# A change to a kernel

A Trainium2 kernel in raw Bass. Each change is traced through the code before it is run; then its result is given, and at the end why.

## The inputs

The reference program's inputs, by name, type and shape:

~~~text
x: float32 [64, 32, 128]
cond_1024: float32 [64, 128]
L0_cond_Wx: float32 [128, 128]
L0_cond_Wh: float32 [128, 128]
L0_cond_b: float32 [128]
L0_ffn_ws1: float32 [128, 128]
L0_ffn_bs1: float32 [128]
L0_ffn_ws2: float32 [128, 128]
L0_ffn_bs2: float32 [128]
L0_ffn_We1: float32 [31, 128, 128]
L0_ffn_Be1: float32 [31, 128]
L0_ffn_We2: float32 [31, 128, 128]
L0_ffn_Be2: float32 [31, 128]
L0_ffn_Wr: float32 [128, 31]
L0_ffn_br: float32 [31]
L1_cond_gate_w: float32 [384, 4]
L1_cond_gate_b: float32 [4]
L1_cond_time_w: float32 [128, 8]
L1_cond_time_b: float32 [8]
L1_cond_ew1: float32 [4, 128, 512]
L1_cond_eb1: float32 [4, 512]
L1_cond_ew2: float32 [4, 512, 128]
L1_cond_eb2: float32 [4, 128]
L1_cond_sw1: float32 [128, 512]
L1_cond_sb1: float32 [512]
L1_cond_sw2: float32 [512, 128]
L1_cond_sb2: float32 [128]
L1_ffn_gate_w: float32 [8, 128]
L1_ffn_w1: float32 [8, 128, 512]
L1_ffn_b1: float32 [8, 512]
L1_ffn_w2: float32 [8, 512, 128]
L1_ffn_b2: float32 [8, 128]
~~~

## The kernel

This version passes the check below. Parts that the changes do not touch are left out, as marked.

~~~python
from contextlib import ExitStack
import concourse.bass as bass
from concourse import mybir
ACT = mybir.ActivationFunctionType
ALU = mybir.AluOpType
AX = mybir.AxisListType.X
F32 = mybir.dt.float32
F32R = mybir.dt.float32r
BF16 = mybir.dt.bfloat16
I32 = mybir.dt.int32
U32 = mybir.dt.uint32
B, T, D = 64, 32, 128
NT = B * T
P = 128
# ... lines 15 to 18 left out
E0, K0 = 31, 3
N0 = E0 + 1
EC, KC = 4, 2
NC_ = EC + 1
EF, KF = 8, 2
FC = 4
H = FC * P
GW = 32
T_HEAD = T_WRIST = T // 3
# ... lines 28 to 30 left out
R_BC = R_B0 + N0
R_BF = R_BC + NC_ * FC
R_YC = R_BF + EF * FC
R_GF = R_YC + NC_
ROWS = R_GF + EF
# ... lines 36 to 39 left out
TR = 256
# ... lines 41 to 43 left out
NT0 = E0 + DYN0
ROWS0 = E0 * STR0 + TR
XR0 = 12
# ... lines 47 to 56 left out
SEEN = {0: (0, NT), 1: (0, NT), 2: None, 3: (T_HEAD * B, NT), 4: (0, NT)}
def y_bank(u):
    return (0, SQ)[u] if u < 2 else (u + 1) % 2
def columns(e, q):
    a, b = q * C0, (q + 1) * C0
    if e == 2:
        lo, hi = T_HEAD * B, (T_HEAD + T_WRIST) * B
        spans = [(a, min(b, lo)), (max(a, hi), b)]
    else:
        lo, hi = SEEN[e]
# ... lines 67 to 70 left out
UNITS = [(0, q, 0, C0) for q in ORDER]
# ... lines 72 to 75 left out
GROUPS = [(4 * q, 4, max(u for u in range(NU) if UNITS[u][1] == q)) for q in range(Q1 - 1)]
# ... lines 77 to 82 left out
def cast_by_vector(u, f):
    return f == FC - 1 and u % 2 == 0
N_CAST = [sum(cast_by_vector(u, f) for u in range(n // FC + 1) for f in range(FC if u < n // FC else n % FC + 1))
          for n in range(ITEMS)]
def adds_upto(u):
# ... lines 88 to 103 stand in the diff
    with ctx:
        TOP = 207 * KB
        base = (nc.sbuf_base + 63) // 64 * 64
        ctx.enter_context(nc.sbuf_tensor("arena", [P, TOP // 4], F32))
        def at(name, offset, shape, dt):
            return nc.alloc_sbuf_tensor_at(name, shape, dt, offset=base + offset)
        free = [190 * KB + 896]
        def sb(name, shape, dt):
            size = 1
            for n in shape[1:]:
                size *= n
            size *= 2 if dt == BF16 else 4
            t = at(name, free[0], shape, dt)
            free[0] += (size + 31) // 32 * 32
            assert free[0] <= TOP, (name, free[0])
            return t
        def sem(name):
# ... lines 121 to 140 stand in the diff
        wc1 = at("wc1", 64 * KB, [P, NC_, 2, H], F32R)
        wc2 = at("wc2", 84 * KB, [P, NC_, 2, H], F32R)
        rawc1 = at("rawc1", 64 * KB, [P, NC_, 2, H], F32)
        rawc2 = at("rawc2", 84 * KB, [P, NC_, 2, H], F32)
        b2diag = at("b2diag", 0, [P, TILES, D], F32)
        xtok = at("xtok", 114 * KB, [P, 2, 4, D], F32)
        hid0 = at("hid0", 109 * KB, [P, 3, C0], F32)
        yg0 = at("yg0", 129 * KB, [P, 3, C0], F32)
# ... lines 149 to 155 stand in the diff
        xr_b = at("xr_b", 24 * KB, [P, XR0 // 2, 2, D], F32)
        yr = at("yr", 167 * KB, [P, 4, 2, D], F32)
        hr = at("hr", 171 * KB, [P, 3, TR], F32)
        xs0 = at("xs0", 175 * KB, [P, 3, TR], F32)
        w1d0 = at("w1d0", 187 * KB, [P, 2, D], F32)
# ... lines 161 to 167 stand in the diff
        empty9 = at("empty9", 104 * KB, [P, S1, ROW], F32)
        nat = at("nat", 182 * KB, [P, TILES, D], F32)
        stage = at("stage", 182 * KB, [P, TILES, ROW], F32)
# ... lines 171 to 188 left out
        cols = sb("cols", [P, ROWS], F32)
# ... lines 190 to 255 left out
        cnt = sb("cnt", [P, EF], F32)
        below = sb("below", [P, P], BF16)
# ... lines 258 to 278 stand in the diff
        xd = nc.dram_tensor("xd", (ROWS0, D), F32, kind="Internal").ap()
        yd = nc.dram_tensor("yd", (NT0 * TR, D), F32, kind="Internal").ap()
        disp = nc.dram_tensor("disp", (RANKS * S1, ROW), F32, kind="Internal").ap()
        out2 = nc.dram_tensor("out2_d", (NT, D), F32, kind="Internal").ap()
        disp_rs = disp.rearrange("(r s) c -> r s c", s=S1)
        disp_k = disp.rearrange("(k p s) c -> k p (s c)", p=P, s=S1)
        out_rows = out.rearrange("b t d -> (b t) d")
# ... lines 286 to 296 left out
        s_g0a = [sem(f"s_g0a{p}") for p in range(2)]
        s_yst = [sem(f"s_yst{k}") for k in range(4)]
# ... lines 299 to 306 stand in the diff
        s_sum = sem("s_sum")
# ... lines 308 to 334 left out
        s_v = sem("s_v")
# ... lines 336 to 367 left out
        s_exc = sem("s_exc")
# ... lines 369 to 375 stand in the diff
        s_gatp = sem("s_gatp")
# ... lines 377 to 385 left out
        s_idx = sem("s_idx")
# ... lines 387 to 402 stand in the diff
        out_v = out.rearrange("b (i s) d -> s b i d", s=2)
        out2_v = out2.rearrange("(b i s) d -> s b i d", b=B, s=2)
# ... lines 405 to 411 left out
        def multi(row, engine, most):
            return nc.values_load_multi_w_load_instructions(
                row, engines=[engine], min_val=0, max_val=most,
                skip_runtime_bounds_check_because="the tables hold every value below its limit")[1]
        def dense_gate(n):
            k = n - J0
            if n < N_A:
                return g0a[:, k // NG0 % 2, k % NG0, :]
# ... lines 420 to 427 stand in the diff
            added(eng, NTAU - 1)
            for k in parts:
                eng.dma_start(o1[:, 4 * k:4 * k + 4, :], out_p[:, 4 * k:4 * k + 4, :]).then_inc(s_yst[k], 16)
# ... lines 431 to 448 stand in the diff
                for s in range(2):
# ... lines 450 to 500 left out
            def load0(t):
                at_row = (t * STR0 if t < E0 else first_of0[t - E0])
                rows_of = xd[at_row:at_row + TR, :] if t < E0 else xd[bass.ds(at_row, TR), :]
# ... lines 504 to 517 left out
            for t in range(NT0):
                store0(t)
                if t + XR0 < NT0:
                    sp.wait_ge(s_tr, t + 1)
# ... lines 522 to 530 left out
                                     (ew2[e - 1] if e else sw2).rearrange("(c p) f -> p c f", p=P)).then_inc(s_wc2, 16)
# ... lines 532 to 548 stand in the diff
                    sp.dma_start(out_v[s, :, 4 * q:4 * q + 4, :],
                                 xtok[64 * s:64 * s + 64, q % 2, :, :]).then_inc(s_base[q % 2], 16)
            for k in range(2):
                sp.wait_ge(s_base[k], 64)
# ... lines 553 to 578 stand in the diff
                for s in range(2):
# ... lines 580 to 597 stand in the diff
            sp.wait_ge(s_fin, 64)
        @block.gpsimd
        def _(pool):
            G = nc.gpsimd
            G.memset(ident[:], 0.0).then_inc(s_zero, 1)
# ... lines 603 to 605 left out
            for table in (lg0, take8, lgc, lgf, take8c, take8f):
                G.memset(table[:], NEG).then_inc(s_const, 1)
            G.memset(gates[:, :, E0:N0], 1.0).then_inc(s_const, 1)
            made = [0]
            def link(ins):
                made[0] += 1
                ins.then_inc(s_pk, 1)
                pool.wait_ge(s_pk, made[0])
            link(G.iota(ci[:], pattern=[[1, 32]], base=0, channel_multiplier=0))
# ... lines 615 to 621 stand in the diff
            link(G.memset(ones_b[:], 1.0))
            link(G.affine_select(out=below[:], in_=ones_b[:], compare_op=ALU.is_gt, fill=0.0, base=0,
# ... lines 624 to 628 left out
            G.memset(empty9[:, :, D:D + 1].bitcast(I32), AWAY).then_inc(s_away, 1)
            pool.wait_ge(s_xp, TILES)
            G.memset(zero0[:], 0.0).then_inc(s_away, 1)
# ... lines 632 to 666 left out
            for i in range(T0):
                for k in range(K0):
                    G.indirect_dma_start(
                        out=ygat[:, i, k, :], out_offset=None, in_=yd,
                        in_offset=bass.IndirectOffsetOnAxis(ap=idxy[:, i, k:k + 1].bitcast(U32), axis=0),
                        bounds_check=NT0 * TR - 1, oob_is_err=False).then_inc(s_gath[i // 4], 16)
# ... lines 673 to 688 left out
            def send(most, ready):
                n = sent
                while n < len(to_send) and n < sent + most and to_send[n][0] < ready:
                    g, i, k = to_send[n]
                    if n == 0:
                        pool.wait_ge(s_fill, 16 * (E0 + 1 + N_PIECE))
# ... lines 695 to 701 left out
            for u in range(NU):
                if u == Q1 + 1:
# ... lines 704 to 724 stand in the diff
        def _(act):
            A = nc.scalar
            act.dma_start(wx[:], Wx).then_inc(s_rnnw, 16)
            act.dma_start(rb_c[:], rb.unsqueeze(1)).then_inc(s_rnnw, 16)
            act.wait_ge(s_cond, 2)
            nc.scalar.activation(silu_e[:], cond2[:], ACT.Exp, scale=-1.0).then_inc(s_silue, 1)
            def route_exp(q, cut, n, shifts):
                act.wait_ge(s_shift, shifts)
                nc.scalar.activation(ex[:, cut, 0:n], g_r1[:, cut, 0:n], ACT.Exp).then_inc(s_ex, 1)
            act.wait_ge(s_rnnw, 64)
            for t in range(T):
                act.wait_ge(s_step, t + 1)
                A.activation(h_f[:, t * B:(t + 1) * B], ps[:, t % 2, 0:B], ACT.Tanh,
                             bias=rb_c[:, 0:1]).then_inc(s_h, 1)
# ... lines 739 to 743 left out
            def item0(n):
# ... lines 745 to 751 left out
                A.activation(hid0[:, n % 3, :], bank(z_bank(n)), ACT.Gelu,
                             bias=cols[:, R_B0 + e:R_B0 + e + 1]).then_inc(s_hid0, 1)
            for n in range(N_A):
                item0(n)
            def wc_high(k):
                w, raw, e = (wc1, rawc1, k) if k < NC_ else (wc2, rawc2, k - NC_)
# ... lines 758 to 762 left out
            for t in range(NT0):
                act.wait_ge(s_m1, t + 1)
                if t < E0:
                    bias = cols[:, R_B0 + 1 + t:R_B0 + 2 + t]
                else:
                    act.wait_ge(s_w1d0, 2 * (t - E0) + 2)
                    bias = b1d0[:, (t - E0) % 2:(t - E0) % 2 + 1]
# ... lines 770 to 783 left out
            def tokens_out(g):
                i, n, _ = GROUPS[g]
# ... lines 786 to 788 left out
            for u in range(NU):
                e, q, lo, hi = UNITS[u]
                for f in range(FC):
                    n = FC * u + f
                    src = bank(4 + n % 4)[:, lo:hi]
                    bias = cols[:, R_BC + e * FC + f:R_BC + e * FC + f + 1]
# ... lines 795 to 800 left out
                    if not cast_by_vector(u, f):
                        if n >= RING:
                            act.wait_ge(s_y, n - RING + 1)
                        A.activation(hid_hi[:, n % RING, lo:hi], src, ACT.Gelu_apprx_tanh,
                                     bias=bias).then_inc(s_hia, 1)
# ... lines 806 to 811 left out
                    if n in (22, 25, 28, 31):
# ... lines 813 to 816 left out
                        A.activation(xtok[:, k % 2, :, :], bank(3).rearrange("p (i d) -> p i d", d=D),
                                     ACT.Copy).then_inc(s_xte, 1)
                    if n == 16:
                        act.wait_ge(s_lac, 1)
                        A.activation(la[:], ps[:, 2, 0:EC], ACT.Copy).then_inc(s_la, 1)
                    if n == 18:
                        act.wait_ge(s_shc, 1)
                        A.activation(ex_c[:], sh_c[:], ACT.Exp).then_inc(s_exc, 1)
                    if n == 22:
                        act.wait_ge(s_gcp, 1)
                        A.activation(gc_T[:].rearrange("p e b -> p (e b)"), ps[:, 2, 64:64 + EC * B],
                                     ACT.Copy).then_inc(s_gcT, 1)
# ... lines 829 to 833 left out
            A.activation(gat[:], stage[:, :, D + 1:ROW], ACT.Exp).then_inc(s_gexp, 1)
            for k in range(4):
# ... lines 836 to 885 stand in the diff
            chain = [0]
            def link(ins):
                chain[0] += 1
                ins.then_inc(s_v, 1)
                dve.wait_ge(s_v, chain[0])
# ... lines 891 to 901 left out
            V.tensor_tensor(silu2[:], cond2[:], silu_e[:], ALU.mult).then_inc(s_silu, 1)
# ... lines 903 to 1196 left out
            def evac(u):
                e, q, a, b = UNITS[u]
                bias = cols[:, R_YC + e:R_YC + e + 1]
                dve.wait_ge(s_y, FC * u + FC)
                if e == 0:
                    V.tensor_scalar(c_f[:, q * C0:(q + 1) * C0], bank(y_bank(u)), bias, None, ALU.add).then_inc(s_ev, 1)
# ... lines 1203 to 1205 left out
                V.scalar_tensor_tensor(yg[:, u % 2, a:b].rearrange("p (t b) -> p t b", b=B),
                                       bank(y_bank(u))[:, a:b].rearrange("p (t b) -> p t b", b=B), bias,
                                       gc_T[:, e - 1, :].unsqueeze(1).broadcast_to([P, (b - a) // B, B]),
                                       ALU.add, ALU.mult).then_inc(s_ev, 1)
            def own_add(u):
                _, q, a, b = UNITS[u]
                dve.wait_ge(s_ev, u + 1)
                add = V.tensor_tensor(c_f[:, q * C0 + a:q * C0 + b], c_f[:, q * C0 + a:q * C0 + b],
                                      yg[:, u % 2, a:b], ALU.add)
                if u in ENDS:
# ... lines 1216 to 1233 stand in the diff
                link(V.tensor_copy(lgf[:, 0:nt, 0:EF],
                                   ps[:, 2, 320:320 + nt * EF].rearrange("p (i e) -> p i e", e=EF)))
                for i in range(nt):
                    V.max(top8f[:, i, :], lgf[:, i, 0:EF]).then_inc(s_v, 1)
                    chain[0] += 1
                dve.wait_ge(s_v, chain[0])
                link(V.tensor_copy(take8f[:, 0:nt, 0:KF], top8f[:, 0:nt, 0:KF]))
                for i in range(nt):
                    V.match_replace(left_f[:, i, :], take8f[:, i, :], lgf[:, i, :], TAKEN).then_inc(s_v, 1)
                    chain[0] += 1
                dve.wait_ge(s_v, chain[0])
                V.tensor_tensor(taken_f[:, i0:i0 + nt, :], left_f[:, 0:nt, 0:EF], lgf[:, 0:nt, 0:EF],
                                ALU.not_equal).then_inc(s_tk, 1)
                V.tensor_tensor(stage[:, i0:i0 + nt, D + 1:ROW], lgf[:, 0:nt, 0:EF],
                                top8f[:, 0:nt, 0:1].broadcast_to([P, nt, EF]), ALU.subtract).then_inc(s_row, 1)
            def route1_places(g):
                i0, nt, _ = GROUPS[g]
# ... lines 1251 to 1256 left out
                V.tensor_reduce(pick[:, 0:nt, 0], slotv[:, 0:nt, :], AX, ALU.max).then_inc(s_v, 1)
                V.tensor_reduce(pick[:, 0:nt, 1], slotv[:, 0:nt, :], AX, ALU.add).then_inc(s_v, 1)
                chain[0] += 2
                dve.wait_ge(s_v, chain[0])
                link(V.tensor_tensor(pick[:, 0:nt, 1], pick[:, 0:nt, 1], pick[:, 0:nt, 0], ALU.subtract))
                V.tensor_scalar(idx[:, i0:i0 + nt, :], pick[:, 0:nt, :], -1.0, None, ALU.add).then_inc(s_idx, 1)
                link(V.tensor_tensor(cnt[:], cnt[:], ranks[:, nt, :], ALU.add))
                V.scalar_tensor_tensor(run9[:], ranks[:, nt, :], float(S1), run9[:],
# ... lines 1265 to 1273 stand in the diff
                link(V.tensor_tensor(t_past[:], cf[0:1, 0:DYN].unsqueeze(2).broadcast_to([1, DYN, EF]),
                                     t_end[:].unsqueeze(1).broadcast_to([1, DYN, EF]), ALU.is_ge))
                link(V.tensor_reduce(t_e[:], t_past[:], AX, ALU.add))
# ... lines 1277 to 1283 stand in the diff
                dve.wait_ge(s_gexp, 1)
                link(V.tensor_reduce(gsum[:], gat[:], AX, ALU.add))
                link(V.reciprocal(grec[:], gsum[:]))
                link(V.tensor_tensor(gat[:], gat[:], taken_f[:], ALU.mult))
                V.tensor_tensor(gat[:], gat[:], grec[:].unsqueeze(2).broadcast_to([P, TILES, EF]),
# ... lines 1289 to 1296 stand in the diff
                    n = FC * u + f
                    if cast_by_vector(u, f):
# ... lines 1299 to 1301 left out
                    lo(n, a, b)
                    if f == FC - 1 and u:
# ... lines 1304 to 1311 stand in the diff
                        x1(2)
                        x1_lo(2)
# ... lines 1314 to 1333 left out
            route1_top(NG - 1)
# ... lines 1335 to 1395 stand in the diff
        def _(pe):
            M = nc.tensor
            def mm3(o, wts, src, start=True, stop=True):
                (wa, wb), (va, vb) = wts, src
                M.matmul(o, wa, va, start=start, stop=False, skip_group_check=True)
                M.matmul(o, wa, vb, start=False, stop=False, skip_group_check=True)
                return M.matmul(o, wb, va, start=False, stop=stop, skip_group_check=True)
            def x_tile(i):
# ... lines 1404 to 1407 left out
                M.transpose(ps[:, 4 + i % 2, 0:P], nat[:, i, :], ident[:]).then_inc(s_xp, 1)
# ... lines 1409 to 1412 left out
            M.transpose(ps[:, 6, 0:B], cond_n[:], ident[0:B, 0:B]).then_inc(s_condp, 1)
# ... lines 1414 to 1445 left out
            def ranks0(q):
# ... lines 1447 to 1451 left out
                M.matmul(to[:, 0:4, :], below[:], taken[:, 4 * q:4 * q + 4, 0:E0], start=True, stop=False,
                         skip_group_check=True)
# ... lines 1454 to 1614 left out
            def tokens(g):
                i0, nt, _ = GROUPS[g]
# ... lines 1617 to 1630 left out
            def ranks(g):
                i0, nt, _ = GROUPS[g]
# ... lines 1633 to 1693 left out
            M.transpose(ps[:, 2, 128:256], gat[:].rearrange("p i e -> p (i e)"), ident[:]).then_inc(s_gatp, 1)
            pe.wait_ge(s_b2, 16 * TILES)
            pe.wait_ge(s_gatT, 1)
            for k in range(4):
# ... lines 1698 to 1743 stand in the diff
            _, expert_of = nc.values_load_multi_w_load_instructions(
                tab[0:1, 1, 0:DYN], engines=[mybir.EngineType.PE], min_val=0, max_val=EF - 1,
# ... lines 1746 to 1755 stand in the diff
_INS = ['x', 'cond_1024', 'L0_cond_Wx', 'L0_cond_Wh', 'L0_cond_b', 'L0_ffn_ws1', 'L0_ffn_bs1', 'L0_ffn_ws2',
# ... lines 1757 to 1775 left out
~~~

## The check

Each version is built for the chip and then run in the instruction-level simulator with its race detector on. The run must end, and the outputs must be finite and agree with the reference within bounds. A version can fail by a data race, a semaphore race, a deadlock, NaN or inf, wrong values, a read of memory that it has not written, or a refusal by the build. The simulator fills memory that was never written with NaN and refuses most reads of bytes that still belong to an earlier tile.

## Change 1, to the kernel above

~~~diff
--- before.py
+++ after.py
@@ -88,16 +88,18 @@
     return sum(1 for a in ADDS if a <= u)
 S1 = EF + 1
 ROW = D + 1 + EF
-TS = 256
+TS = 128
 STATIC = EF
 DYN = NT * KF // TS - 1
 NTAU = STATIC + DYN
+NPAIR = (NTAU + 1) // 2
 RANKS = NT
+M1 = RANKS // TS - 1
 N_PIECE = RANKS // P
 AWAY = 1 << 20
 XR = 16
 KB = 1024
-WR = 4
+W1 = 4
 def build(nc, x, cond, Wx, Wh, rb, ws1, bs1, ws2, bs2, We1, Be1, We2, Be2, Wr, br,
           cgw, cgb, ctw, ctb, ew1, eb1, ew2, eb2, sw1, sb1, sw2, sb2, fgw, fw1, fb1, fw2, fb2, out):
     ctx = ExitStack()
@@ -121,20 +123,17 @@
             return ctx.enter_context(nc.semaphore(name))
         x_f = at("x_f", 0, [P, NT], F32)
         xrow_a = at("xrow_a", 96 * KB, [P, XR, 2, ROW], F32)
-        xrow_b = at("xrow_b", 8 * KB, [P, NTAU - XR, 2, ROW], F32)
+        xrow_b = at("xrow_b", 8 * KB, [P, NPAIR - XR, 2, ROW], F32)
         h_f = at("h_f", 8 * KB, [P, NT], F32)
         c_f = at("c_f", 8 * KB, [P, NT], F32)
-        w1d = at("w1d", 74 * KB, [P, 2, 2, H], F32R)
+        w1d = at("w1d", 74 * KB, [P, W1, H], F32)
         in_hi = at("in_hi", 16 * KB, [P, NT], F32R)
         in_lo = at("in_lo", 24 * KB, [P, NT], F32R)
-        hid2h = at("hid2h", 16 * KB, [P, FC, TS], F32R)
-        hid2l = at("hid2l", 20 * KB, [P, FC, TS], F32R)
-        xs_hl = at("xs_hl", 24 * KB, [P, 3, 2, TS], F32R)
+        xs1 = at("xs1", 24 * KB, [P, 3, 2 * TS], F32)
+        hid1 = at("hid1", 118 * KB, [P, 3, FC, 2 * TS], F32)
         raw1 = at("raw1", 135 * KB, [P, N0, D], F32)
         raw2 = at("raw2", 151 * KB, [P, N0, D], F32)
-        wf2 = at("wf2", 32 * KB, [P, EF, FC, 2, P], F32R)
-        rawf_a = at("rawf_a", 64 * KB, [P, 2, H], F32)
-        rawf_b = at("rawf_b", 84 * KB, [P, 2, H], F32)
+        wf2 = at("wf2", 32 * KB, [P, EF, FC, P], F32)
         yg = at("yg", 109 * KB, [P, 2, C0], F32)
         g0a = at("g0a", 64 * KB, [P, 2, NG0, C0], F32)
         g0c = at("g0c", 32 * KB, [P, 2, 2, C0], F32)
@@ -149,7 +148,7 @@
         hid = at("hid", 118 * KB, [P, 4, C0], F32)
         hid_hi = at("hid_hi", 126 * KB, [P, RING, C0], F32R)
         hid_lo = at("hid_lo", 138 * KB, [P, RING, C0], F32R)
-        wf1 = at("wf1", 150 * KB, [P, EF, 2, H], F32R)
+        wf1 = at("wf1", 150 * KB, [P, EF, H], F32)
         gates_T = at("gates_T", 167 * KB, [GW, NT], F32)
         stage0 = at("stage0", 84 * KB, [P, T0, D], F32)
         xr_a = at("xr_a", 16 * KB, [P, XR0 // 2, 2, D], F32)
@@ -161,7 +160,6 @@
         zero0 = at("zero0", 189 * KB, [P, 2, D], F32)
         ygat = at("ygat", 168 * KB, [P, T0, K0, D], F32)
         ysb = at("ysb", 82 * KB, [P, 3, 2, D], F32)
-        bsb = at("bsb", 85 * KB, [P, 2, 2, D], F32)
         o2 = at("o2", 88 * KB, [P, TILES, D], F32)
         obias = at("obias", 88 * KB, [P, TILES, D], F32)
         o1 = at("o1", 16 * KB, [P, TILES, D], F32)
@@ -258,21 +256,22 @@
         ones_b = sb("ones_b", [P, P], BF16)
         ci = sb("ci", [P, 32], I32)
         cf = sb("cf", [P, 32], F32)
-        kk = sb("kk", [P, EF - 1], F32)
+        kk = sb("kk", [P, M1], F32)
         upto = sb("upto", [P, EF, EF], F32)
+        t_more = at("t_more", 48 * KB, [1, EF, M1], F32)
         t_cmp = sb("t_cmp", [1, EF, EF], F32)
         t_m = sb("t_m", [1, EF], F32)
         t_end = sb("t_end", [1, EF], F32)
-        t_past = sb("t_past", [1, DYN, EF], F32)
-        t_pm = sb("t_pm", [1, DYN, EF], F32)
+        t_past = at("t_past", 49 * KB, [1, DYN, EF], F32)
+        t_pm = at("t_pm", 50 * KB, [1, DYN, EF], F32)
         t_e = sb("t_e", [1, DYN], F32)
         t_off = sb("t_off", [1, DYN], F32)
-        tab = sb("tab", [1, 2, 16], I32)
+        tab = sb("tab", [1, 2, 32], I32)
         exf = sb("exf", [P, 4, 2, EF], F32)
         ssum_f = sb("ssum_f", [P, 2], F32)
         rsum_f = sb("rsum_f", [P, 2], F32)
         g_f = sb("g_f", [P, 4, 2], F32)
-        b1d = sb("b1d", [P, 2, FC], F32)
+        b1d = sb("b1d", [P, W1, FC], F32)
         ps = ctx.enter_context(nc.psum_tensor("ps", [P, 8, 512], F32))
         bank = lambda n: ps[:, n, :]
         gt_d = nc.dram_tensor("gt_d", (GW, C0), F32, kind="Internal").ap()
@@ -299,8 +298,10 @@
         s_fill = sem("s_fill")
         s_base = [sem(f"s_base{p}") for p in range(2)]
         s_disp = sem("s_disp")
-        s_ld = [sem(f"s_ld{k}") for k in range(NTAU)]
-        s_w1d = [sem(f"s_w1d{k}") for k in range(2)]
+        s_ld = [sem(f"s_ld{k}") for k in range(NPAIR)]
+        s_w1d = [sem(f"s_w1d{k}") for k in range(W1)]
+        s_wf1 = sem("s_wf1")
+        s_wf2 = sem("s_wf2")
         s_sa = [sem(f"s_sa{k}") for k in range(2)]
         s_gath = s_sa + [s_disp]
         s_o2 = sem("s_o2")
@@ -369,7 +370,6 @@
         s_gc = sem("s_gc")
         s_gcp = sem("s_gcp")
         s_gcT = sem("s_gcT")
-        s_wfl = sem("s_wfl")
         s_b2z = sem("s_b2z")
         s_gexp = sem("s_gexp")
         s_gat = sem("s_gat")
@@ -387,16 +387,13 @@
         s_run = sem("s_run")
         s_tab = sem("s_tab")
         s_tr = sem("s_tr")
-        s_xhi = sem("s_xhi")
         s_xlo = sem("s_xlo")
         s_m1 = sem("s_m1")
         s_ra = sem("s_ra")
         s_rb = sem("s_rb")
-        s_hl = sem("s_hl")
         s_exf = sem("s_exf")
         s_g = sem("s_g")
         s_m2 = sem("s_m2")
-        s_bs = sem("s_bs")
         s_yev = sem("s_yev")
         block = ctx.enter_context(nc.Block())
         x_v = x.rearrange("b (i s) d -> s b i d", s=2)
@@ -420,8 +417,14 @@
             return g0c[:, (k - NA) // 2 % 2, (k - NA) % 2, :]
         def by_act(n):
             return n + 1 - N_CAST[n]
-        def added(eng, t):
-            eng.wait_ge(s_sa[t % 2], 16 * 4 * K0 + 32 * (t // 2 + 1))
+        def added(eng, h):
+            eng.wait_ge(s_sa[h % 2], 16 * 4 * K0 + 16 * (h // 2 + 1))
+        def two(t):
+            return [(a, 2 * t + a) for a in range(2) if 2 * t + a < NTAU]
+        def rows_in(t):
+            return 16 if 2 * t < STATIC else 16 * len(two(t))
+        def loaded(t):
+            return rows_in(t) + (16 * (NT0 // XR0) if t < XR0 else 0)
         def xrow(t):
             return xrow_a[:, t, :, :] if t < XR else xrow_b[:, t - XR, :, :]
         def merge(eng, parts):
@@ -431,18 +434,12 @@
             for k in parts:
                 eng.wait_ge(s_sum, k + 1)
                 eng.dma_start(out_p[:, 4 * k:4 * k + 4, :], o1[:, 4 * k:4 * k + 4, :]).then_inc(s_fin, 16)
-        def hid_at(t, f):
-            return hid[:, 2 * (t % 2) + f // 2, TS * (f % 2):TS * (f % 2) + TS]
-        def hid_pair(t, h):
-            return hid[:, 2 * (t % 2) + h, :]
-        def split_at(t, f, hi):
-            if t % 3 == 2:
-                return (hid2h if hi else hid2l)[:, f, :]
-            return (hid_hi if hi else hid_lo)[:, 2 * (t % 3) + f // 2, TS * (f % 2):TS * (f % 2) + TS]
-        def split_pair(t, h, hi):
-            if t % 3 == 2:
-                return (hid2h if hi else hid2l)[:, 2 * h:2 * h + 2, :].rearrange("p a b -> p (a b)")
-            return (hid_hi if hi else hid_lo)[:, 2 * (t % 3) + h, :]
+        def hid_at(t, f, a):
+            return hid1[:, t % 3, f, TS * a:TS * a + TS]
+        def first_at(t, f, a):
+            return bank(2 + 2 * (t % 2) + f // 2)[:, 2 * TS * (f % 2) + TS * a:2 * TS * (f % 2) + TS * a + TS]
+        def out_at(t, a):
+            return bank(6 + a)[:, P * (t % 2):P * (t % 2) + P]
         @block.sync
         def _(sp):
             def quarter(q):
@@ -532,17 +529,10 @@
             for k in range(2, (E0 - NA + 1) // 2):
                 sp.wait_ge(s_hg0, NA + 2 * k - 2)
                 gates_c(k)
-            def wf_load(k):
-                e, layer = k // 2, k % 2
-                dst = (rawf_a, rawf_b)[k % WR // 2][:, k % 2, :]
-                if layer == 0:
-                    sp.dma_start(dst, fw1[e]).then_inc(s_yst[k % WR], 16)
-                else:
-                    sp.dma_start(dst.rearrange("p (c f) -> p c f", f=P),
-                                 fw2[e].rearrange("(c p) f -> p c f", p=P)).then_inc(s_yst[k % WR], 16)
             sp.wait_ge(s_y, 4 * FC)
-            for k in range(WR):
-                wf_load(k)
+            sp.dma_start(wf1[:], fw1.rearrange("e k f -> k e f")).then_inc(s_wf1, 16)
+            for e in range(EF):
+                sp.dma_start(wf2[:, e, :, :], fw2[e].rearrange("(c p) f -> p c f", p=P)).then_inc(s_wf2, 16)
             for q in range(Q1):
                 sp.wait_ge(s_xte, q + 1)
                 for s in range(2):
@@ -553,26 +543,26 @@
             sp.wait_ge(s_b2z, 1)
             for i in range(TILES):
                 sp.dma_start(b2diag[i * EF:(i + 1) * EF, i, :], fb2).then_inc(s_b2, 16)
-            for k in range(WR, 2 * EF):
-                sp.wait_ge(s_wfl, k - WR + 1)
-                wf_load(k)
             def load(t):
-                rows_of = disp_rs[0:TS, t, :] if t < STATIC else disp[bass.ds(first_of[t - STATIC], TS, step=S1), :]
-                sp.dma_start(xrow(t), rows_of.rearrange("(a p) c -> p a c", p=P)).then_inc(s_ld[t], 16)
-            def weights(t):
-                j = t - STATIC
+                if 2 * t < STATIC:
+                    sp.dma_start(xrow(t), disp_rs[0:TS, 2 * t:2 * t + 2, :]).then_inc(s_ld[t], 16)
+                    return
+                for a, h in two(t):
+                    sp.dma_start(xrow(t)[:, a, :], disp[bass.ds(first_of[h - STATIC], TS, step=S1), :]
+                                 ).then_inc(s_ld[t], 16)
+            def weights(j):
                 e = expert_of[j]
-                if j >= 2:
-                    sp.wait_ge(s_m1, NT0 + 2 * (t - 2) + 2)
-                    sp.wait_ge(s_rb, t - 1)
+                t = (STATIC + j) // 2
+                if j >= W1:
+                    sp.wait_ge(s_m1, NT0 + 2 * (t - W1 // 2) + 2)
+                    sp.wait_ge(s_rb, t - W1 // 2 + 1)
                 else:
-                    sp.wait_ge(s_wfl, 2 * EF)
-                sp.dma_start(w1d[:, j % 2, :, :].bitcast(F32),
-                             wf1[:, bass.ds(e, 1), :, :].rearrange("p o a b -> p (o a) b").bitcast(F32)
-                             ).then_inc(s_w1d[j % 2], 16)
-                sp.dma_start(b1d[:, j % 2, :], cols[:, bass.ds(e * FC + R_BF, FC)]).then_inc(s_w1d[j % 2], 16)
+                    sp.wait_ge(s_wf1, 16)
+                sp.dma_start(w1d[:, j % W1, :], wf1[:, bass.ds(e, 1), :].rearrange("p o f -> p (o f)")
+                             ).then_inc(s_w1d[j % W1], 16)
+                sp.dma_start(b1d[:, j % W1, :], cols[:, bass.ds(e * FC + R_BF, FC)]).then_inc(s_w1d[j % W1], 16)
             sp.wait_ge(s_disp, 16 * (T0 * K0 + 4 * K0 + TILES * KF))
-            for t in range(STATIC):
+            for t in range(STATIC // 2):
                 load(t)
             for k in range(4):
                 sp.wait_ge(s_ob, k + 1)
@@ -580,18 +570,15 @@
                     sp.dma_start(out2_v[s, :, 4 * k:4 * k + 4, :],
                                  obias[64 * s:64 * s + 64, 4 * k:4 * k + 4, :]).then_inc(s_base2, 16)
             sp.wait_ge(s_tab, 5)
-            _, first_of = nc.values_load_multi_w_load_instructions(
-                tab[0:1, 0, 0:DYN], engines=[mybir.EngineType.SP], min_val=0, max_val=(RANKS - TS) * S1 + EF,
-                skip_runtime_bounds_check_because="tables() holds every value below its limit")
-            _, expert_of = nc.values_load_multi_w_load_instructions(
-                tab[0:1, 1, 0:DYN], engines=[mybir.EngineType.SP], min_val=0, max_val=EF - 1,
-                skip_runtime_bounds_check_because="tables() holds every value below its limit")
-            weights(STATIC)
-            weights(STATIC + 1)
-            for t in range(STATIC, NTAU):
+            expert_of = multi(tab[0:1, 1, 0:W1], mybir.EngineType.SP, EF - 1)
+            for j in range(W1):
+                weights(j)
+            first_of = multi(tab[0:1, 0, 0:DYN], mybir.EngineType.SP, (RANKS - TS) * S1 + EF)
+            for t in range(STATIC // 2, NPAIR):
                 load(t)
-            for t in range(STATIC + 2, NTAU):
-                weights(t)
+            expert_of += multi(tab[0:1, 1, W1:DYN], mybir.EngineType.SP, EF - 1)
+            for j in range(W1, DYN):
+                weights(j)
             added(sp, NTAU - 2)
             sp.dma_start(o2[:], out2.rearrange("(p r) d -> p r d", r=TILES)).then_inc(s_o2, 16)
             merge(sp, (0, 2))
@@ -615,7 +602,7 @@
             link(G.tensor_copy(cf[:], ci[:]))
             link(G.tensor_copy(run9[:], cf[:, 1:EF + 1]))
             link(G.memset(cnt[:], 0.0))
-            link(G.tensor_scalar(kk[:], cf[:, 1:EF], float(TS), None, ALU.mult))
+            link(G.tensor_scalar(kk[:], cf[:, 1:M1 + 1], float(TS), None, ALU.mult))
             link(G.memset(upto[:], 1.0))
             link(G.affine_select(out=upto[:], in_=upto[:], compare_op=ALU.is_ge, fill=0.0, base=0,
                                  pattern=[[1, EF], [-1, EF]], channel_multiplier=0))
@@ -704,21 +691,20 @@
                     biases()
                 sent = send(2 if u < NU - 4 else 3, sum(1 for g in range(NG) if ENDS[g] + 4 <= u))
             sent = send(len(to_send), NG)
-            for t in range(NTAU):
-                pool.wait_ge(s_yev, 2 * t + 2)
-                if t == 0:
+            for h in range(NTAU):
+                pool.wait_ge(s_yev, h + 1)
+                if h == 0:
                     for k in range(2):
                         pool.wait_ge(s_base[k], 64)
-                if t == 1:
+                if h == 1:
                     pool.wait_ge(s_base2, 16 * 8)
-                if t >= 2:
-                    added(pool, t - 2)
-                for a in range(2):
-                    G.indirect_dma_start(
-                        out=(out_rows, out2)[t % 2],
-                        out_offset=bass.IndirectOffsetOnAxis(ap=xrow(t)[:, a, D:D + 1].bitcast(U32), axis=0),
-                        in_=ysb[:, t % 3, a, :], in_offset=None, bounds_check=NT - 1, oob_is_err=False,
-                        compute_op=ALU.add).then_inc(s_sa[t % 2], 16)
+                if h >= 2:
+                    added(pool, h - 2)
+                G.indirect_dma_start(
+                    out=(out_rows, out2)[h % 2],
+                    out_offset=bass.IndirectOffsetOnAxis(ap=xrow(h // 2)[:, h % 2, D:D + 1].bitcast(U32), axis=0),
+                    in_=ysb[:, h // 2 % 3, h % 2, :], in_offset=None, bounds_check=NT - 1, oob_is_err=False,
+                    compute_op=ALU.add).then_inc(s_sa[h % 2], 16)
             added(pool, NTAU - 1)
             added(pool, NTAU - 2)
         @block.scalar
@@ -836,50 +822,33 @@
                 act.wait_ge(s_obp, k + 1)
                 A.activation(obias[:, 4 * k:4 * k + 4, :].rearrange("p i d -> p (i d)"), bank(4 + k),
                              ACT.Copy).then_inc(s_ob, 1)
-            def split_x(t):
-                act.wait_ge(s_tr, NT0 + t + 1)
-                if t >= 3:
-                    act.wait_ge(s_m1, NT0 + 2 * (t - 3) + 2)
-                A.activation(xs_hl[:, t % 3, 0, :], bank(t % 2)[:, 0:TS], ACT.Copy).then_inc(s_xhi, 1)
             def exps(t):
+                act.wait_ge(s_ld[t], loaded(t))
                 if t >= 4:
-                    act.wait_ge(s_g, t - 3)
-                A.activation(exf[:, t % 4, :, :], xrow(t)[:, :, D + 1:ROW], ACT.Exp).then_inc(s_exf, 1)
+                    act.wait_ge(s_g, 2 * (t - 3))
+                n = len(two(t))
+                A.activation(exf[:, t % 4, 0:n, :], xrow(t)[:, 0:n, D + 1:ROW], ACT.Exp).then_inc(s_exf, 1)
             for t in range(2):
-                split_x(t)
                 exps(t)
-            for t in range(NTAU + 2):
-                if t >= 2:
-                    k = t - 2
-                    act.wait_ge(s_g, k + 1)
-                    for a in range(2):
-                        act.wait_ge(s_m2, 2 * k + a + 1)
-                        if k >= 2:
-                            act.wait_ge(s_yev, 2 * (k - 2) + a + 1)
-                        A.activation(bsb[:, k % 2, a, :], bank(6 + a)[:, P:2 * P], ACT.Copy,
-                                     scale=g_f[:, k % 4, a:a + 1]).then_inc(s_bs, 1)
-                if t < NTAU:
-                    if t >= 2:
-                        act.wait_ge(s_hl, t - 1)
-                    for h in range(2):
-                        act.wait_ge(s_m1, NT0 + 2 * t + h + 1)
-                        if t >= STATIC and h == 0:
-                            act.wait_ge(s_w1d[(t - STATIC) % 2], 32 * ((t - STATIC) // 2 + 1))
-                        for to_hi in range(1 + h):
-                            if to_hi and t >= 3:
-                                act.wait_ge(s_m2, 2 * (t - 3) + 2)
-                            for f in (2 * h, 2 * h + 1):
-                                if t < STATIC:
-                                    bias = cols[:, R_BF + t * FC + f:R_BF + t * FC + f + 1]
-                                else:
-                                    bias = b1d[:, (t - STATIC) % 2, f:f + 1]
-                                op = A.activation(split_at(t, f, True) if to_hi else hid_at(t, f),
-                                                  bank(2 + 2 * (t % 2) + h)[:, TS * (f % 2):TS * (f % 2) + TS],
-                                                  ACT.Relu, bias=bias)
-                        op.then_inc((s_ra, s_rb)[h], 1)
-                        if h == 0 and t + 2 < NTAU:
-                            split_x(t + 2)
-                            exps(t + 2)
+            for t in range(NPAIR):
+                for f in range(FC):
+                    if f % 2 == 0:
+                        act.wait_ge(s_m1, NT0 + 2 * t + f // 2 + 1)
+                    if t >= 3 and f == 0:
+                        act.wait_ge(s_m2, 2 * (t - 3) + 2)
+                    for a, h in two(t):
+                        if h < STATIC:
+                            bias = cols[:, R_BF + h * FC + f:R_BF + h * FC + f + 1]
+                        else:
+                            j = h - STATIC
+                            if f == 0:
+                                act.wait_ge(s_w1d[j % W1], 32 * (j // W1 + 1))
+                            bias = b1d[:, j % W1, f:f + 1]
+                        op = A.activation(hid_at(t, f, a), first_at(t, f, a), ACT.Relu, bias=bias)
+                    if f % 2:
+                        op.then_inc((s_ra, s_rb)[f // 2], 1)
+                    if f == 1 and t + 2 < NPAIR:
+                        exps(t + 2)
             merge(act, (1, 3))
         @block.vector
         def _(dve):
@@ -1216,18 +1185,6 @@
                     add.then_inc(s_c, 1)
                 else:
                     link(add)
-            def wf_split(k):
-                e, layer = k // 2, k % 2
-                raw = (rawf_a, rawf_b)[k % WR // 2][:, k % 2, :]
-                hi, low = wf1[:, e, 0, :], wf1[:, e, 1, :]
-                if layer == 1:
-                    raw = raw.rearrange("p (c f) -> p c f", f=P)
-                    hi, low = wf2[:, e, :, 0, :], wf2[:, e, :, 1, :]
-                dve.wait_ge(s_yst[k % WR], 16 * (NT0 // 4 + k // WR + 1))
-                if k == 2 * (EF - 2):
-                    dve.wait_ge(s_fill, 16 * (E0 + 1 + N_PIECE))
-                link(V.tensor_copy(hi, raw))
-                V.tensor_tensor(low, raw, hi.bitcast(F32), ALU.subtract).then_inc(s_wfl, 1)
             def route1_top(g):
                 i0, nt, _ = GROUPS[g]
                 dve.wait_ge(s_lgf, g + 1)
@@ -1265,9 +1222,9 @@
                                        ALU.mult, ALU.add).then_inc(s_run, 1)
                 dve.wait_ge(s_run, SQ + g + 1)
             def tables():
-                link(V.tensor_tensor(t_cmp[:, :, 0:EF - 1], cnt[0:1, :].unsqueeze(2).broadcast_to([1, EF, EF - 1]),
-                                     kk[0:1, :].unsqueeze(1).broadcast_to([1, EF, EF - 1]), ALU.is_gt))
-                link(V.tensor_reduce(t_m[:], t_cmp[:, :, 0:EF - 1], AX, ALU.add))
+                link(V.tensor_tensor(t_more[:], cnt[0:1, :].unsqueeze(2).broadcast_to([1, EF, M1]),
+                                     kk[0:1, :].unsqueeze(1).broadcast_to([1, EF, M1]), ALU.is_gt))
+                link(V.tensor_reduce(t_m[:], t_more[:], AX, ALU.add))
                 link(V.tensor_tensor(t_cmp[:], upto[0:1, :, :], t_m[:].unsqueeze(1).broadcast_to([1, EF, EF]),
                                      ALU.mult))
                 link(V.tensor_reduce(t_end[:], t_cmp[:], AX, ALU.add))
@@ -1277,7 +1234,7 @@
                 link(V.tensor_tensor(t_pm[:], t_past[:], t_m[:].unsqueeze(1).broadcast_to([1, DYN, EF]), ALU.mult))
                 link(V.tensor_reduce(t_off[:], t_pm[:], AX, ALU.add))
                 link(V.tensor_tensor(t_off[:], cf[0:1, 1:DYN + 1], t_off[:], ALU.subtract))
-                link(V.tensor_scalar(t_off[:], t_off[:], float(RANKS // TS - 1), float(TS * S1), ALU.min, ALU.mult))
+                link(V.tensor_scalar(t_off[:], t_off[:], float(M1), float(TS * S1), ALU.min, ALU.mult))
                 V.tensor_tensor(tab[:, 0, 0:DYN], t_off[:], t_e[:], ALU.add).then_inc(s_tab, 1)
                 V.tensor_scalar(tab[:, 1, 0:DYN], t_e[:], float(EF - 1), None, ALU.min).then_inc(s_tab, 1)
             def gates_of_tokens():
@@ -1289,8 +1246,6 @@
                                 ALU.mult).then_inc(s_gat, 1)
                 dve.wait_ge(s_gatp, 1)
                 V.tensor_copy(gatT[:], ps[:, 2, 128:256]).then_inc(s_gatT, 1)
-            EARLY = 10
-            FIRST_WF = 6
             for u in range(NU):
                 e, q, a, b = UNITS[u]
                 for f in range(FC):
@@ -1304,8 +1259,6 @@
                         evac(u - 1)
                         if u - 1 >= Q1:
                             own_add(u - 1)
-                    if f == 1 and FIRST_WF <= u < FIRST_WF + EARLY:
-                        wf_split(u - FIRST_WF)
                     if n in (3, 4):
                         combine(1, n - 3)
                     if n == 5:
@@ -1335,61 +1288,45 @@
             route1_places(NG - 1)
             gates_of_tokens()
             tables()
-            for k in range(EARLY, 2 * EF):
-                wf_split(k)
             dve.wait_ge(s_tab, 5)
             _, expert_of = nc.values_load_multi_w_load_instructions(
                 tab[0:1, 1, 0:DYN], engines=[mybir.EngineType.DVE], min_val=0, max_val=EF - 1,
                 skip_runtime_bounds_check_because="tables() holds every value below its limit")
-            def split_x(t):
-                dve.wait_ge(s_xhi, t + 1)
-                V.tensor_tensor(xs_hl[:, t % 3, 1, :], bank(t % 2)[:, 0:TS], xs_hl[:, t % 3, 0, :].bitcast(F32),
-                                ALU.subtract).then_inc(s_xlo, 1)
+            def x_rows(t):
+                n = len(two(t)) * TS
+                dve.wait_ge(s_tr, NT0 + t + 1)
+                if t >= 3:
+                    dve.wait_ge(s_m1, NT0 + 2 * (t - 3) + 2)
+                V.tensor_copy(xs1[:, t % 3, 0:n], bank(t % 2)[:, 0:n]).then_inc(s_xlo, 1)
             def gate_f(t):
+                n = len(two(t))
                 dve.wait_ge(s_exf, t + 1)
-                if t >= STATIC:
-                    j = t - STATIC
-                    e = bass.ds(expert_of[j], 1)
-                else:
-                    e = slice(t, t + 1)
-                link(V.tensor_reduce(ssum_f[:], exf[:, t % 4, :, :], AX, ALU.add))
-                link(V.reciprocal(rsum_f[:], ssum_f[:]))
+                link(V.tensor_reduce(ssum_f[:, 0:n], exf[:, t % 4, 0:n, :], AX, ALU.add))
+                link(V.reciprocal(rsum_f[:, 0:n], ssum_f[:, 0:n]))
                 if t >= 4:
                     dve.wait_ge(s_yev, 2 * (t - 4) + 2)
-                V.tensor_tensor(g_f[:, t % 4, :].unsqueeze(2), exf[:, t % 4, :, e], rsum_f[:].unsqueeze(2),
-                                ALU.mult).then_inc(s_g, 1)
+                for a, h in two(t):
+                    e = slice(h, h + 1) if h < STATIC else bass.ds(expert_of[h - STATIC], 1)
+                    V.tensor_tensor(g_f[:, t % 4, a:a + 1], exf[:, t % 4, a, e], rsum_f[:, a:a + 1],
+                                    ALU.mult).then_inc(s_g, 1)
+                dve.wait_ge(s_g, 2 * t + n)
             for t in range(2):
-                split_x(t)
-            for t in range(NTAU + 2):
+                x_rows(t)
+            for t in range(NPAIR + 2):
                 if t >= 2:
-                    k = t - 2
-                    for a in range(2):
-                        dve.wait_ge(s_bs, 2 * k + a + 1)
-                        if k >= 3 and a == 0:
-                            added(dve, k - 3)
-                        V.scalar_tensor_tensor(ysb[:, k % 3, a, :], bank(6 + a)[:, 0:P], g_f[:, k % 4, a:a + 1],
-                                               bsb[:, k % 2, a, :], ALU.mult, ALU.add).then_inc(s_yev, 1)
-                if t < NTAU:
-                    for h in range(2):
-                        if h == 0:
-                            dve.wait_ge(s_ra, t + 1)
-                            if t >= 3:
-                                dve.wait_ge(s_m2, 2 * (t - 3) + 2)
-                            V.tensor_copy(split_pair(t, 0, True), hid_pair(t, 0)).then_inc(s_v, 1)
-                            chain[0] += 1
-                            dve.wait_ge(s_v, chain[0])
-                        else:
-                            dve.wait_ge(s_rb, t + 1)
-                        op = V.tensor_tensor(split_pair(t, h, False), hid_pair(t, h),
-                                             split_pair(t, h, True).bitcast(F32), ALU.subtract)
-                        if h == 0:
-                            if t + 2 < NTAU:
-                                split_x(t + 2)
-                            gate_f(t)
-                    op.then_inc(s_hl, 1)
+                    for a, h in two(t - 2):
+                        dve.wait_ge(s_m2, h + 1)
+                        if h >= 6:
+                            added(dve, h - 6)
+                        V.tensor_scalar(ysb[:, (t - 2) % 3, a, :], out_at(t - 2, a), g_f[:, (t - 2) % 4, a:a + 1],
+                                        None, ALU.mult).then_inc(s_yev, 1)
+                if t + 2 < NPAIR:
+                    x_rows(t + 2)
+                if t < NPAIR:
+                    gate_f(t)
             dve.wait_ge(s_o2, 16)
             for k in range(4):
-                dve.wait_ge(s_yst[k], 16 * (NT0 // 4 + 2 * EF // WR + 1))
+                dve.wait_ge(s_yst[k], 16 * (NT0 // 4 + 1))
                 V.tensor_tensor(o1[:, 4 * k:4 * k + 4, :], o1[:, 4 * k:4 * k + 4, :], o2[:, 4 * k:4 * k + 4, :],
                                 ALU.add).then_inc(s_sum, 1)
         @block.tensor
@@ -1698,46 +1635,40 @@
                 M.matmul(bank(4 + k), gatT[:], b2diag[:, 4 * k:4 * k + 4, :].rearrange("p i d -> p (i d)"),
                          start=True, stop=True).then_inc(s_obp, 1)
             def turn(t):
-                pe.wait_ge(s_ld[t], 16 + (16 * (NT0 // XR0) if t < XR0 else 0))
+                pe.wait_ge(s_ld[t], loaded(t))
                 if t >= 2:
                     pe.wait_ge(s_xlo, NT0 + t - 1)
-                for a in range(2):
+                for a, _ in two(t):
                     op = M.transpose(bank(t % 2)[:, a * P:(a + 1) * P], xrow(t)[:, a, 0:D], ident[:])
                 op.then_inc(s_tr, 1)
             def first(t):
                 pe.wait_ge(s_xlo, NT0 + t + 1)
-                if t < STATIC:
-                    pe.wait_ge(s_wfl, 2 * t + 1)
-                else:
-                    pe.wait_ge(s_w1d[(t - STATIC) % 2], 32 * ((t - STATIC) // 2 + 1))
-                for h in range(2):
+                pe.wait_ge(s_wf1, 16)
+                for _, h in two(t):
+                    if h >= STATIC:
+                        j = h - STATIC
+                        pe.wait_ge(s_w1d[j % W1], 32 * (j // W1 + 1))
+                for f in range(FC):
+                    if t >= 2 and f % 2 == 0:
+                        pe.wait_ge((s_ra, s_rb)[f // 2], t - 1)
+                    for a, h in two(t):
+                        wts = wf1[:, h, :] if h < STATIC else w1d[:, (h - STATIC) % W1, :]
+                        op = M.matmul(first_at(t, f, a), wts[:, f * P:(f + 1) * P],
+                                      xs1[:, t % 3, a * TS:(a + 1) * TS], start=True, stop=True, skip_group_check=True)
+                    if f % 2:
+                        op.then_inc(s_m1, 1)
+            def out_of(t):
+                pe.wait_ge(s_wf2, 16 * EF)
+                for a, h in two(t):
+                    e = slice(h, h + 1) if h < STATIC else bass.ds(expert_of[h - STATIC], 1)
                     if t >= 2:
-                        pe.wait_ge((s_ra, s_rb)[h], t - 1)
-                    for f in (2 * h, 2 * h + 1):
-                        wts = wf1[:, t, :, :] if t < STATIC else w1d[:, (t - STATIC) % 2, :, :]
-                        op = mm3(bank(2 + 2 * (t % 2) + h)[:, TS * (f % 2):TS * (f % 2) + TS],
-                                 (wts[:, 0, f * P:(f + 1) * P], wts[:, 1, f * P:(f + 1) * P]),
-                                 (xs_hl[:, t % 3, 0, :], xs_hl[:, t % 3, 1, :]))
-                    op.then_inc(s_m1, 1)
-            def out_of(t):
-                if t >= STATIC:
-                    j = t - STATIC
-                    e = bass.ds(expert_of[j], 1)
-                else:
-                    e = slice(t, t + 1)
-                pe.wait_ge(s_wfl, 2 * min(t, STATIC - 1) + 2)
-                pe.wait_ge(s_hl, t + 1)
-                for a in range(2):
-                    if t >= 1:
-                        pe.wait_ge(s_yev, 2 * (t - 1) + a + 1)
-                    o = bank(6 + a)
+                        pe.wait_ge(s_yev, 2 * (t - 2) + a + 1)
                     for f in range(FC):
-                        s = slice(a * P, (a + 1) * P)
-                        w = wf2[:, e, f, :, :].rearrange("p o a b -> p (o a b)")
-                        M.matmul(o[:, 0:2 * P], split_at(t, f, True)[:, s], w, start=f == 0, stop=False,
-                                 skip_group_check=True)
-                        op = M.matmul(o[:, 0:P], split_at(t, f, False)[:, s], w[:, 0:P], start=False,
-                                      stop=f == FC - 1, skip_group_check=True)
+                        if a == 0 and f % 2 == 0:
+                            pe.wait_ge((s_ra, s_rb)[f // 2], t + 1)
+                        op = M.matmul(out_at(t, a), hid_at(t, f, a),
+                                      wf2[:, e, f, :].rearrange("p o d -> p (o d)"), start=f == 0, stop=f == FC - 1,
+                                      skip_group_check=True)
                     op.then_inc(s_m2, 1)
             pe.wait_ge(s_ob, 4)
             pe.wait_ge(s_tab, 5)
@@ -1746,10 +1677,10 @@
                 skip_runtime_bounds_check_because="tables() holds every value below its limit")
             for t in range(2):
                 turn(t)
-            for t in range(NTAU + 1):
-                if t < NTAU:
+            for t in range(NPAIR + 1):
+                if t < NPAIR:
                     first(t)
-                if t + 2 < NTAU:
+                if t + 2 < NPAIR:
                     turn(t + 2)
                 if t >= 1:
                     out_of(t - 1)
~~~

### Trace

1. The diff in order.
 - Constants: `TS` 128, `NPAIR`, `M1`, `W1`.
 - Buffers: `xrow_b` and `w1d` reshaped. `xs1`, `hid1`, and single F32 `wf1`/`wf2` replace the hi/lo splits and raw staging; `bsb` is gone. `t_more`, `t_past`, `t_pm` sit at 48 to 50 KB; `tab` and `b1d` grow.
 - Semaphores: `s_wf1`, `s_wf2` in; `s_wfl`, `s_xhi`, `s_hl`, `s_bs` out; `s_ld` has `NPAIR` entries, `s_w1d` four.
 - Helpers: `added`, `two`, `rows_in`, `loaded`, `hid_at`, `first_at` (banks 2–5), `out_at` (banks 6, 7).
 - Sync: direct weight loads, paired row loads, register loads split.
 - Pool: `kk`, and one scatter per half tile.
 - Scalar: `exps` and four ReLU blocks per pair. Vector: `wf_split` gone, `tables`, `x_rows`, `gate_f`, one-operand evacuation. Tensor: `turn`, `first`, `out_of`.

2. Sizes. `DYN` = 2048·2/128 − 1 = 31, `NTAU` = 39, `NPAIR` = 20, `M1` = 15. `two(19)` holds only h = 38. `xrow_b` has 4 slots and 16 + 4 = 20, so every pair has its own slot. `cf` has 32 columns, so `cf[0:1, 1:DYN + 1]` ends exactly at 32, and `tab` has 32 columns for 31 values. The extra tiles number at most floor((4096 − 1)/128) = 31, so none is lost.

3. Tables. `t_m` counts k in 1..15 with cnt > 128k, which is ceil(cnt/128) − 1 for a nonzero count. The largest row is 15·128·9 + 8 + 127·9 = 18431, the last of 2048·9. `t_more` takes 480 bytes; `t_past` and `t_pm` take 992 each, under their 1 KB spacing, past the end of `wf2` at 48 KB. The old `wf2` covered 48 to 52 KB with expert 4, written by Vector before `tables()`. No printed live buffer stands there.

4. Do the new weight loads overwrite something live? `wf1` is 8·512·4 = 16 KB at 150 to 166 KB, and `wf2` is 16 KB at 32 to 48 KB. Both follow `sp.wait_ge(s_y, 4 * FC)`. `raw2` (151 to 167 KB) and `g0c` belong to the first layer. The old code wrote these regions later, from unit 6. The buffers on lines 171 to 188, and the Tensor lines ordering layer 0 before the units, are left out; among printed names no live reader is found.

5. Reader waits on weights. `first` waits `s_wf1` 16 for one DMA, and `out_of` waits 16·8 for eight. `w1d` takes two DMAs per j, and the wait is 32·(j//4 + 1). Reuse at j = 4 (pair 6) waits `s_m1` NT0 + 10 and `s_rb` 5, which are pair 4's users of j = 0 and 1. At j = 30 (pair 19) the previous user j = 26 is pair 17, and `s_m1` waits NT0 + 36. This closes. `w1d` overlays `wc1`, which is dead once `s_tab` reaches 5, since Vector has waited for the last `s_y`.

6. Row loads. Static pairs 0..3 use one DMA of [128, 2, 137], so `rows_in` is 16. Pair 4 uses two, so 32; pair 19 uses one, so 16. Scalar's `exps` and Tensor's `turn` both wait for the full amount, as the Trainium skill's DMA page's warning about two DMAs that share a semaphore calls for.

7. Scatter counts. Even h number 20 and odd 19. `added(38)` asks 16·20 and `added(37)` 16·19 above the base. `ysb` slot `h // 2 % 3` was last used by h − 6, and Vector waits `added(dve, h - 6)`. `merge` reads `out` after 38 and sync reads `out2` after 37. The final `s_yst` value drops the four loads per slot that the weights used to add; consistent.

8. SBUF rings. `xs1` slot reuse at t = 3 waits `s_m1` NT0 + 2, so both first-layer increments of pair 0. `hid1` reuse at t = 3 waits `s_m2` 2. `exf` at t = 4 waits `s_g` 2, and `g_f` at t = 4 waits `s_yev` 2. At t = 19 the counts stay valid because only the last pair is short. `hid1` at 118 to 130 KB lies over `hid` and early `hid_hi`, finished before `first(0)` on the Tensor queue.

9. Deadlock? Tensor issues first(t), turn(t+2), out_of(t−1). Vector issues evacuation t−2, x_rows(t+2), gate_f(t). Evacuation t−2 needs out_of(t−2), which comes in Tensor trip t−1, needing x_rows(t−1) from Vector trip t−3 or the prologue. x_rows(t+2) needs turn(t+2), which precedes out_of(t−1) and needs x_rows(t). No cycle.

10. Legality. F32 operands go to matmul as in the kept `gatT` by `b2diag` product. The evacuation reads one PSUM tensor and writes SBUF. Register use on DVE, PE and SP grows to 31 or more values; the printed lines give no limit.

11. PSUM of the first layer. Banks 2 + 2·(t%2) + f//2 are rewritten only after `s_ra`/`s_rb` reach t − 1, and Scalar reads after both f of the bank. Banks 0 and 1 are rewritten after `s_xlo` NT0 + t − 1. Both are ordered by whole bank.

12. PSUM of the second layer. `out_at` is `bank(6 + a)[:, P * (t % 2):P * (t % 2) + P]`: pairs t and t − 1 share a bank in different columns. Tensor waits `pe.wait_ge(s_yev, 2 * (t - 2) + a + 1)`, and nothing at t = 1. The old wait named t − 1. Is Vector's read of pair t − 1 ordered before Tensor's write of pair t in some other way?

13. For t = 1, Vector reads bank 6 columns 0:128 in its trip 2, after `s_m2` reaches 1. Tensor then runs out_of(0) for bank 7, first(2), turn(4), out_of(1). first(2) and turn(4) need `x_rows(2)`, from Vector trip 0, before that read. out_of(1) needs `s_ra` 2 from Scalar, whose `exps(2)` and `exps(3)` need no `s_g`. So nothing orders Vector's read of bank 6 against out_of(1)'s write to columns 128:256.

14. A middle trip, t = 10. out_of(10) needs `s_yev` 17 and 18 (pair 8), x_rows(11) from Vector trip 9 after evacuation 7, and `exps(11)`, which needs gate_f(7). Evacuation 9 is in Vector trip 11. It is unordered again, and Vector may be held by `added(dve, h - 6)` so that its read falls late, beside Tensor's writes. The Trainium skill's PSUM page says that two engines on one bank and quadrant collide even at disjoint columns, that hardware does not arbitrate, and that guards go by bank.

15. Accumulation bits are not at fault: out_of(t) starts with `start=f == 0`, and the other half's group is already closed, so clearing the bank's bits loses no sum.

16. Weighing: counts, rings, tables and scatter close. The fault met first is the unordered Tensor write and Vector read in bank 6 or 7. It does not overlap in bytes, so a check by bytes would miss it; a bank check would report it. Second are the unseen buffers under the early weight loads. The forecast is a PSUM bank conflict, with real doubt about whether timing or the detector exposes it.

Verdict before the run: it fails with a data race (chance of passing: 42 in 100).

### Result

The version failed with a data race.

~~~text
PsumBankConflict: PSUM bank conflict (core 0): PE WRITE(ps) and the earlier DVE READ(ps) both use PSUM bank 6, partitions 0-31, and nothing orders them: the earlier instruction is DVE instruction #632 and engine PE is only synchronized with DVE instructions through #622.
Prior Instruction I-5082 : DVE TensorScalarPtr wait:S[s_m2]>=1 out=[dt.float32@ysb_87_set:[[768, 128], [1, 128]]] in=[dt.float32@ps_set+3072:[[4096, 128], [1, 128]], dt.float32@g_f_197_set:[[8, 128], [1, 1]]] op0=AluOpType.mult reverse0=False op1=AluOpType.bypass reverse1=False apply_transpose=False is_tensor_scalar_addr=False is_scalar_tensor_tensor=False is_tensor_tensor_scan=False negate_second_output=False  update:S[s_yev]++1
Current Instruction I-7689 :  PE Matmult wait:S[s_ra]>=2 out=[dt.float32@ps_set+3200:[[4096, 128], [1, 128]]] in=[dt.float32@wf2_61_set+1024:[[4096, 128], [1, 128]], dt.float32@hid1_58_set+1024:[[3072, 128], [1, 128]]] start_tensor_calc=True stop_tensor_calc=False tile_size=(128, 128) tile_position=(0, 0) 
~~~

## Trying a fix

Steps 12 to 14 found this. DVE #632, waiting `s_m2` 1, reads pair 0 in bank 6; the PE matmul, waiting `s_ra` 2, writes pair 1 there, synchronized only through #622. A repair that keeps `out_at`'s banks must wait for pair t - 1's evacuation of the same bank.

~~~diff
--- before.py
+++ after.py
@@ -1662,6 +1662,6 @@
                 for a, h in two(t):
                     e = slice(h, h + 1) if h < STATIC else bass.ds(expert_of[h - STATIC], 1)
-                    if t >= 2:
-                        pe.wait_ge(s_yev, 2 * (t - 2) + a + 1)
+                    if t >= 1:
+                        pe.wait_ge(s_yev, 2 * (t - 1) + a + 1)
                     for f in range(FC):
                         if a == 0 and f % 2 == 0:
~~~

For half a, the count 2(t − 1) + a + 1 includes Vector's read of that bank for pair t − 1; every pair before 19 is full. No cycle arises: that read needs `out_of(t - 1)`, and the preceding `x_rows(t + 2)` needs `turn(t + 2)`, both issued earlier on Tensor. Scatter waits concern only older halves. The remaining risk is a later fault hidden by this stop, such as dynamic weights, the short pair or the final merge. Chance of passing: 88 in 100.

The patched version passed the check.

The pass confirms that waiting for pair t − 1's evacuation of the same bank is enough for the check; the patched version was not run on a chip. The patch cures the fault. It gives up the overlap of that read with Tensor's next write in the bank, so the alternating column halves in `out_at` no longer buy any. The printed lines show no second place to mend.

## Why change 1 failed

The rule, from the Trainium skill's PSUM page, is that two engines using one bank and 32-partition quadrant must be ordered even when their columns differ. Before change 1, Tensor's `s_yev` wait named the same half of the 256-row tile t − 1, the tile before in that bank. A chip would be harmed whenever the two overlap in time: the page measured Tensor writes against Vector reads at disjoint columns raising `PSUM_COLLISION`, with wrong reads.

The trace in hindsight. The forecast was right. Steps 12 and 13 decided it. Step 1's "one scatter per half tile" is loose: each of the `NTAU` scatters moves one whole 128-row tile, which is half of a pair. Step 14's repeat at t = 10 recounts correctly, but the failing run stopped before it. Step 4 rested on left-out lines; the patched version keeps those early weight loads, so its pass settles that doubt for the simulator alone. The doubt whether the detector exposes disjoint columns is settled: it does.

To carry over. When a change splits one PSUM bank into halves used in turn by Tensor and Vector, check that each Tensor write is ordered, by its own wait or through a chain of waits, against every Vector access anywhere in that bank and quadrant, not only in the same columns.
